# A change to a kernel

A Trainium2 kernel in raw Bass. Each change is traced through the code before it is run; then its result is given, and at the end why.

## The inputs

From the reference program:

~~~python
kernel_name = 'mk_adj_resnorm_d1_adj_r2_b74223'
_drawn_inputs = setup_inputs
def setup_inputs(seed: int=0):
    np.random.seed(seed)
    _w = jnp.asarray
    def _rec_inputs():
        import jax
        import jax.numpy as jnp
        _gk = jax.random.key(seed)
        x = -0.000125 + 0.9999 * jax.random.normal(jax.random.fold_in(_gk, 1), (16, 512, 512), jnp.float32)
        _a = jax.random.bernoulli(jax.random.fold_in(_gk, 2), 0.0078125, (16, 512, 512))
        _a = jnp.logical_or(_a, jnp.swapaxes(_a, -1, -2))
        _a = jnp.logical_or(_a, jnp.eye(512, dtype=bool))
        _af = _a.astype(jnp.float32)
        _af = _af * jax.random.uniform(jax.random.fold_in(_gk, 3), (16, 512, 512), jnp.float32, 0.05, 0.999994)
        adj = _af
        return (x, adj)
    x, adj = _rec_inputs()
    def _L0_gnn_setup():
        import jax, jax.numpy as jnp
        import numpy as np
        B, N, H, E = (64, 256, 512, 4)
        BN_EPS = 1e-05
        key = jax.random.key(seed)
        ks = jax.random.split(key, 6)
        x = jax.random.normal(ks[0], (B, N, H), dtype=jnp.float32)
        adj = jax.random.uniform(ks[1], (B, N, N), dtype=jnp.float32)
        stdv = 1.0 / np.sqrt(H)
        expert_w = jax.random.uniform(ks[2], (E, H, H), minval=-stdv, maxval=stdv, dtype=jnp.float32)
        r_std = 1.0 / np.sqrt(H)
        router_w = jax.random.uniform(ks[3], (H, E), minval=-r_std, maxval=r_std, dtype=jnp.float32)
        router_b = jax.random.uniform(ks[4], (E,), minval=-r_std, maxval=r_std, dtype=jnp.float32)
        bn_gamma = jnp.ones((E, H), dtype=jnp.float32)
        bn_beta = jnp.zeros((E, H), dtype=jnp.float32)
        return {'x': x, 'adj': adj, 'router_w': router_w, 'router_b': router_b, 'expert_w': expert_w, 'bn_gamma': bn_gamma, 'bn_beta': bn_beta}
    _L0_gnn_all = _L0_gnn_setup()
    _L0_gnn_in = {k: v for k, v in _L0_gnn_all.items() if k in ('router_w', 'router_b', 'expert_w', 'bn_gamma', 'bn_beta')}
    del _L0_gnn_all
    return {'x': x, 'adj': adj, 'L0_gnn_router_w': _L0_gnn_in['router_w'], 'L0_gnn_router_b': _L0_gnn_in['router_b'], 'L0_gnn_expert_w': _L0_gnn_in['expert_w'], 'L0_gnn_bn_gamma': _L0_gnn_in['bn_gamma'], 'L0_gnn_bn_beta': _L0_gnn_in['bn_beta']}
def setup_inputs(seed=0):
    import zlib
    import numpy as np
    out = dict(_drawn_inputs(seed))
    spreads = {'L0_gnn_bn_gamma': (1.0, 0.2), 'L0_gnn_bn_beta': (0.0, 0.1)}
    factors = {}
    for name, (base, spread) in spreads.items():
        noise = np.random.default_rng([zlib.crc32(name.encode()), seed]).standard_normal(out[name].shape)
        drawn = base * np.exp(spread * noise) if base else spread * noise
        out[name] = jnp.asarray(drawn.astype(out[name].dtype))
    for name, factor in factors.items():
        out[name] = (out[name] * factor).astype(out[name].dtype)
    return out
~~~

## The kernel

This version passes the check below. Lines that stand in the diff are not repeated here, as marked.

~~~python
from contextlib import ExitStack
import concourse.bass as bass
from concourse import mybir
P = 128
F32 = mybir.dt.float32
F32R = mybir.dt.float32r
I32 = mybir.dt.int32
ALU = mybir.AluOpType
ACT = mybir.ActivationFunctionType
AX_X = mybir.AxisListType.X
def build(nc, x, adj_t, w, router_wt, router_b, gamma, beta, out):
    B, N, H = x.shape
    E = w.shape[0]
    C = H // P
    SLOT = C * N
    LOADS = 4
    X0, OUT0, T0 = 0, 6, 6 + B
    SLOTS = T0 + 2
    BN_EPS = LN_EPS = 1e-5
    assert N == H == C * P
    x_by4 = x.rearrange("b (p c) h -> b p (c h)", c=C)
    adj_by4 = adj_t.rearrange("b (p c) n -> b p (c n)", c=C)
    w_v = w.rearrange("e (c p) k -> e p c k", p=P)
    x_rows = x.rearrange("b (c p) h -> b p c h", p=P)
    out_rows = out.rearrange("b (c p) h -> b p c h", p=P)
    with ExitStack() as ctx:
        def sb(name, shape, dt=F32):
            return ctx.enter_context(nc.sbuf_tensor(name, shape, dt))
        def sem(name):
            return ctx.enter_context(nc.semaphore(name))
        arena = sb("arena", [P, SLOTS * SLOT])
        base = nc.lookup_mloc("arena").addr
        def split_part(name, slot):
            return nc.alloc_sbuf_tensor_at(name, [P, C, N], F32R, offset=base + slot * SLOT * 4)
        xhi, xlo = split_part("xhi", 0), split_part("xlo", 1)
# ... lines 36 to 46 stand in the diff
        xsum = sb("xsum", [P, H])
        junk = sb("junk", [P, H])
        racc = sb("router_partial", [P, E])
        ones = sb("ones", [P, P])
        ident = sb("ident", [P, P])
        scores = sb("scores", [P, E])
        best = sb("best", [P, 1])
        rank = sb("rank", [P, E])
        high = sb("high", [P, 1])
        down = sb("down", [P, E])
        top1 = sb("top1", [P, B], I32)
        top1f = sb("top1f", [P, B])
        iota = sb("iota", [P, E])
        mask = sb("mask", [P, E, B])
        cnt = sb("cnt", [P, E])
        rcnt = sb("rcnt", [P, E])
        st6 = sb("bn_parts", [P, C, 6])
        half_sq = sb("half_sq", [P, C, 2])
        half_sum = sb("half_sum", [P, C, 2])
        mv = sb("sums_of_batch", [P, B, 2, C])
        tot = sb("expert_sums", [P, E, 2, C])
        avg = sb("expert_means", [P, E, 2, C])
        var = sb("expert_var", [P, E, C])
        std = sb("expert_std", [P, E, C])
# ... lines 71 to 87 stand in the diff
        xhi_done, ahi_done, whi_done, thi_done = sem("xhi_done"), sem("ahi_done"), sem("whi_done"), sem("thi_done")
        xlo_done, alo_done, wlo_done, tlo_done = sem("xlo_done"), sem("alo_done"), sem("wlo_done"), sem("tlo_done")
        xsum_step, xsum_done, racc_done = sem("xsum_step"), sem("xsum_done"), sem("racc_done")
        scores_done, scores_read = sem("scores_done"), sem("scores_read")
        best_done, rank_done, high_done, top1_done = sem("best_done"), sem("rank_done"), sem("high_done"), sem("top1_done")
        t_full = sem("t_full")
        t_used = sem("t_used")
        o_full = sem("o_full")
        o_kept = sem("o_kept")
        bn_done, half_step, mv_done = sem("bn_done"), sem("half_step"), sem("mv_done")
        coef_step = sem("coef_step")
        var_done, std_done = sem("var_done"), sem("std_done")
        coef_done = sem("coef_done")
        loaded_row = [sem(f"loaded_row{q}") for q in range(LOADS)]
        aff_v, aff_a = sem("aff_v"), sem("aff_a")
# ... lines 103 to 140 stand in the diff
                    j = j0 + q
# ... lines 142 to 192 stand in the diff
                    act.wait_ge(t_used, (C - 1) * (i - 1) + c + 1)
                elif not first:
                    act.wait_ge(o_full, C * i)
                nc.scalar.activation(thi[:, c, :], t_bank[c][:, :], ACT.Copy).then_inc(thi_done, 1)
            def keep(i):
                for c in range(C):
                    act.wait_ge(o_full, C * i + c + 1)
                    nc.scalar.activation(slot(OUT0 + i, c), o_bank[c][:, :], ACT.Copy).then_inc(o_kept, 1)
            def step(i, keeps=True, w=True, following=True, first=False):
                if keeps:
                    keep(i - 2)
                if w:
                    w_hi(i - 1, first=isinstance(i, int) and i == 1)
                if following:
                    x_hi(i + 1)
                t_hi(i, 0, first)
                if following:
# ... lines 210 to 224 stand in the diff
            def affine(j, q, first=False):
                if not first:
                    act.wait_ge(turned, C * (j - 1))
                for c in range(AFF_DVE, C):
# ... lines 229 to 234 stand in the diff
                    nc.scalar.activation(squares[c], slot(X0 + j, c), ACT.Square, bias=nm[q][:, c:c + 1],
                                         accum_out=ssq[q][:, c:c + 1]).then_inc(sq_done, 1)
                act.wait_ge(sq_done, C * (j + 1))
                if not (isinstance(j, int) and j < 2):
                    act.wait_ge(rs_done, j - 1)
                nc.scalar.activation(sd[q][:, :], ssq[q][:, :], ACT.Sqrt, bias=eps[:, 0:1],
                                     scale=1.0 / H).then_inc(sd_done, 1)
            act.wait_ge(coef_done, 1)
            affine(0, 0, first=True)
# ... lines 244 to 257 stand in the diff
            nc.vector.memset(eps[:, :], BN_EPS).then_inc(const_set, 1)
# ... lines 259 to 275 stand in the diff
                                        ALU.subtract).then_inc(tlo_done, 1)
            def route(i, first=False):
                if first:
                    dve.wait_ge(loaded_const, 64)
                else:
                    dve.wait_ge(scores_done, i)
                dve.wait_ge(xsum_done, i + 1)
                for e in range(E):
                    if e or not first:
# ... lines 285 to 297 stand in the diff
                dve.wait_ge(best_done, i + 1)
                nc.vector.scalar_tensor_tensor(rank[:, :], scores[:, :], best[:, 0:1], down[:, :], ALU.is_ge,
                                               ALU.mult).then_inc(rank_done, 1)
                dve.wait_ge(rank_done, i + 1)
                nc.vector.tensor_reduce(high[:, :], rank[:, :], AX_X, ALU.max).then_inc(high_done, 1)
                dve.wait_ge(high_done, i + 1)
                nc.vector.tensor_scalar(top1[:, bass.ds(i, 1)], high[:, :], -1.0, float(E), ALU.mult,
                                        ALU.add).then_inc(top1_done, 1)
            def bn(i, first=False):
                for c in range(C):
                    dve.wait_ge(o_kept, C * i + c + 1)
                    if not first and not c:
                        dve.wait_ge(mv_done, 2 * i)
                    nc.vector.bn_stats(st6[:, c, :], slot(OUT0 + i, c)).then_inc(bn_done, 1)
                m, v = (st6[:, :, :].rearrange("p c (h s) -> p c h s", h=2)[:, :, :, t] for t in (1, 2))
                dve.wait_ge(bn_done, C * (i + 1))
                nc.vector.tensor_tensor(half_sq[:, :, :], m, m, ALU.mult).then_inc(half_step, 1)
                nc.vector.tensor_tensor(mv[:, bass.ds(i, 1), 0].rearrange("p b c -> p (b c)"), m[:, :, 0], m[:, :, 1],
                                        ALU.add).then_inc(mv_done, 1)
                dve.wait_ge(half_step, 2 * i + 1)
                nc.vector.scalar_tensor_tensor(half_sum[:, :, :], half_sq[:, :, :], N / 2, v, ALU.mult,
                                               ALU.add).then_inc(half_step, 1)
# ... lines 320 to 331 stand in the diff
                if following:
                    a_lo(i + 1)
                t_lo(i, 1)
                t_lo(i, 2)
# ... lines 336 to 374 stand in the diff
            dve.wait_ge(std_done, 1)
            link(nc.vector.reciprocal(std[:, :, :], std[:, :, :]))
            link(nc.vector.tensor_tensor(ab[:, :, 0], std[:, :, :], gb[:, 0], ALU.mult))
            link(nc.vector.tensor_tensor(ab[:, :, 1], mean_e, ab[:, :, 0], ALU.mult))
            link(nc.vector.tensor_tensor(ab[:, :, 1], gb[:, 1], ab[:, :, 1], ALU.subtract))
            by_batch = prod.rearrange("p (s b e) -> p s b e", s=2 * C, b=B)
            link(nc.vector.tensor_tensor(
                by_batch,
                ab[:, :, :, :].rearrange("p e s c -> p (s c) e").unsqueeze(2).broadcast_to([P, 2 * C, B, E]),
                mask[:, :, :].rearrange("p e b -> p b e").unsqueeze(1).broadcast_to([P, 2 * C, B, E]), ALU.mult))
            nc.vector.tensor_reduce(abb[:, :, :, :].rearrange("p s c b -> p (s c) b"), by_batch, AX_X,
                                    ALU.add).then_inc(coef_done, 1)
            dve.wait_ge(coef_done, 1)
            def affine(j, q, first=False):
                if not first:
                    dve.wait_ge(turned, C * (j - 1))
                for c in range(AFF_DVE):
                    nc.vector.tensor_scalar(slot(T0 + q, c), slot(OUT0 + j, c), abb[:, 0, c, bass.ds(j, 1)],
                                            abb[:, 1, c, bass.ds(j, 1)], ALU.mult, ALU.add).then_inc(aff_v, 1)
            def rows(j, q, l):
                dve.wait_ge(loaded_row[l], (j - l) * (16 // LOADS) + 16)
                for c in range(C):
                    dve.wait_ge(turned, C * j + c + 1)
                    nc.vector.scalar_tensor_tensor(slot(X0 + j, c), bank[C * q + c][:, :], 0.0, slot(X0 + j, c), ALU.max,
# ... lines 399 to 411 stand in the diff
            affine(1, 1, first=True)
            rows(0, 0, 0)
            affine(2, 0)
            rows(1, 1, 1)
            final(0, 0)
            with dve.Fori(2, B - 5, 4) as j0:
                for u in range(4):
                    j, q = j0 + u, u % 2
                    affine(j + 1, 1 - q)
                    rows(j, q, (2 + u) % LOADS)
                    final(j - 1, 1 - q)
            affine(B - 1, 1)
            rows(B - 2, 0, (B - 2) % LOADS)
            final(B - 3, 1)
            rows(B - 1, 1, (B - 1) % LOADS)
            final(B - 2, 0)
            final(B - 1, 1)
        @block.tensor
        def _(pe):
            def product(dst, parts, start, stop):
                (shi, slo), (mhi, mlo) = parts
# ... lines 433 to 452 stand in the diff
                        mm = product(t_bank[h][:, :], ((xhi[:, m, cols], xlo[:, m, cols]), (ahi[:, m, :], alo[:, m, :])),
# ... lines 454 to 463 stand in the diff
                        mm = product(o_bank[k][:, :], ((whi[:, h, cols], wlo[:, h, cols]), (thi[:, h, :], tlo[:, h, :])),
                                     h == 0, h == C - 1)
                        if h == C - 1:
# ... lines 467 to 479 stand in the diff
                for n in range(C):
                    if not first:
                        pe.wait_ge(summed, C * (j - 2) + n + 1)
                    for k in range(C):
                        mm = nc.tensor.transpose(bank[C * q + n][:, k * P:(k + 1) * P],
                                                 arena[:, (T0 + q) * SLOT + k * N + n * P:][:, 0:P], ident[:, :])
                    mm.then_inc(turned, 1)
            pe.wait_ge(ident_set, 2)
            pe.wait_ge(o_kept, C * B)
            turn(0, 0, first=True)
            turn(1, 1, first=True)
            with pe.Fori(2, B - 1, 2) as j0:
                for q in range(2):
                    turn(j0 + q, q)
def kernel(x, adj, L0_gnn_router_w, L0_gnn_router_b, L0_gnn_expert_w, L0_gnn_bn_gamma, L0_gnn_bn_beta):
    import numpy as np
    import concourse.bacc as bacc
    from concourse import mybir as mb
    from concourse.bass_utils import run_bass_kernel_spmd
    E, H = L0_gnn_bn_gamma.shape
    layout = {
        "x": np.ascontiguousarray(x),
        "adj_t": np.ascontiguousarray(np.swapaxes(adj, 1, 2)),
        "w": np.ascontiguousarray(L0_gnn_expert_w),
        "router_wt": np.ascontiguousarray(np.transpose(L0_gnn_router_w)).reshape(-1),
        "router_b": np.ascontiguousarray(L0_gnn_router_b),
        "gamma": np.ascontiguousarray(np.transpose(np.reshape(L0_gnn_bn_gamma, (E, H // 128, 128)), (2, 0, 1))),
        "beta": np.ascontiguousarray(np.transpose(np.reshape(L0_gnn_bn_beta, (E, H // 128, 128)), (2, 0, 1))),
    }
    nc = bacc.Bacc("TRN2", target_bir_lowering=False, num_devices=1)
    aps = [nc.dram_tensor(f"{k}_dram", v.shape, mb.dt.float32, kind="ExternalInput").ap() for k, v in layout.items()]
    out = nc.dram_tensor("out_dram", layout["x"].shape, mb.dt.float32, kind="ExternalOutput").ap()
    build(nc, *aps, out)
    r = run_bass_kernel_spmd(nc, [{f"{k}_dram": v for k, v in layout.items()}], core_ids=[0])
    return r.results[0]["out_dram"]
~~~

## The check

Each version is built for the chip and then run in the instruction-level simulator with its race detector on. The run must end, and the outputs must be finite and agree with the reference within bounds. A version can fail by a data race, a semaphore race, a deadlock, NaN or inf, wrong values, a read of memory that it has not written, or a refusal by the build. The simulator fills memory that was never written with NaN and refuses most reads of bytes that still belong to an earlier tile. The race detector takes semaphore waits and drains, with what follows from them, as order. Queue order serves between TensorE's matmuls and transposes, except in the row-tile case below; on another engine it does not order a compute instruction's write after an earlier compute instruction's read, whatever the distance. It also counts as data races, when nothing orders them, two engines on one PSUM bank and 32-partition quadrant, reads included; two matmuls from different row tiles of one tiling mode into one bank and quadrant; and two Pool instructions in which different Q7 cores both read or both write the same 16 partitions, the cores being counted from each operand's start partition. A wait on an engine's compute instruction covers its earlier compute instructions. Most reads of SBUF or PSUM bytes last written under another tensor's name are refused, padding included.

## Change 1, to the kernel above

~~~diff
--- before.py
+++ after.py
@@ -36,11 +36,14 @@
         ahi, alo = split_part("ahi", 2), split_part("alo", 3)
         whi, wlo = split_part("whi", 4), split_part("wlo", 5)
         thi, tlo = split_part("thi", T0), split_part("tlo", T0 + 1)
+        xhi0, xlo0 = split_part("xhi0", OUT0), split_part("xlo0", OUT0 + 1)
+        ahi0, alo0 = split_part("ahi0", OUT0 + 2), split_part("alo0", OUT0 + 3)
+        whi_last, wlo_last = split_part("whi_last", 2), split_part("wlo_last", 3)
         def slot(s, c=None, n=1):
             if c is None:
                 return arena[:, bass.ds(s * SLOT, SLOT)]
             return arena[:, bass.ds(s * SLOT + c * N, n * N)]
-        x_stage, a_stage, w_stage = OUT0 + B - 2, OUT0 + B - 1, 5
+        x_stage, a_stage, w_stage, w_stage_last = OUT0 + B - 2, OUT0 + B - 1, 5, 3
         rw = sb("router_w_rows", [P, E, H])
         rb = sb("router_b_rows", [P, E])
         gb = sb("gamma_beta", [P, 2, E, C])
@@ -71,17 +74,18 @@
         ab = sb("scale_shift", [P, E, 2, C])
         abb = sb("scale_shift_of_batch", [P, 2, C, B])
         eps = sb("eps", [P, 1])
-        s1 = [sb(f"rowsum{q}", [P, C]) for q in range(2)]
-        nm = [sb(f"negmean{q}", [P, C]) for q in range(2)]
-        ssq = [sb(f"rowsq{q}", [P, C]) for q in range(2)]
-        sd = [sb(f"rowstd{q}", [P, C]) for q in range(2)]
-        rs = [sb(f"rowrstd{q}", [P, C]) for q in range(2)]
+        row_stats = sb("row_stats", [P, 6, 2, C])
+        s1, nm, ssq, sd, rs, nmr = ([row_stats[:, t, q] for q in range(2)] for t in range(6))
+        weight = xsum[:, 0:2 * E * B].rearrange("p (s e b) -> p s e b", s=2, e=E)
+        last_share = xsum[:, 2 * E * B:2 * E * (B + C)].rearrange("p (s e c) -> p s e c", s=2, e=E)
         prod = rw[:, 0, :]
         squares = [junk[:, :]] + [rw[:, e, :] for e in range(1, C)]
         bank = [ctx.enter_context(nc.psum_tensor(f"bank{i}", [P, 512], F32)) for i in range(8)]
         t_bank, o_bank = bank[:4], bank[4:]
         scores_ps = t_bank[C - 1]
         loaded_const = sem("loaded_const")
+        loaded_xc = [sem(f"loaded_x_chunk{c}") for c in range(C)]
+        loaded_ac = [sem(f"loaded_a_chunk{c}") for c in range(C)]
         loaded_x, loaded_a, loaded_w = sem("loaded_x"), sem("loaded_a"), sem("loaded_w")
         const_set = sem("const_set")
         ident_set = sem("ident_set")
@@ -103,38 +107,52 @@
         turned = sem("turned")
         summed = sem("summed")
         nm_done, sq_done, sd_done, rs_done = sem("nm_done"), sem("sq_done"), sem("sd_done"), sem("rs_done")
-        fin_done = sem("fin_done")
+        nmr_done = sem("nmr_done")
+        fin_done, fin_a = sem("fin_done"), sem("fin_a")
         stored = sem("stored")
         AFF_DVE = 2
         AFF_ACT = C - AFF_DVE
+        FIN_DVE = 3
+        FIN_ACT = C - FIN_DVE
         block = ctx.enter_context(nc.Block())
         @block.sync
         def _(sp):
-            def load_xa(i, first=False):
-                if not first:
-                    sp.wait_ge(xlo_done, i)
-                    sp.wait_ge(xsum_done, i)
+            def load_chunks(i):
+                for c in range(C):
+                    if i:
+                        sp.wait_ge(xlo_done, C * (i - 1) + c + 1)
+                        sp.wait_ge(xsum_done, i)
+                    sp.dma_start(slot(x_stage, c), x_by4[i, :, c * H:(c + 1) * H]).then_inc(loaded_xc[c], 16)
+                    if i:
+                        sp.wait_ge(alo_done, C * (i - 1) + c + 1)
+                    sp.dma_start(slot(a_stage, c), adj_by4[i, :, c * N:(c + 1) * N]).then_inc(loaded_ac[c], 16)
+            def load_xa(i):
+                sp.wait_ge(xlo_done, C * i)
+                sp.wait_ge(xsum_done, i)
                 sp.dma_start(slot(x_stage), x_by4[bass.ds(i, 1)].rearrange("b p f -> (b p) f")).then_inc(loaded_x, 16)
-                if not first:
-                    sp.wait_ge(alo_done, i)
+                sp.wait_ge(alo_done, C * i)
                 sp.dma_start(slot(a_stage), adj_by4[bass.ds(i, 1)].rearrange("b p f -> (b p) f")).then_inc(loaded_a, 16)
-            load_xa(0, first=True)
+            load_chunks(0)
             sp.dma_start(rw[:, :, :].rearrange("p e h -> p (e h)"), router_wt.partition_broadcast(P)).then_inc(loaded_const, 16)
             sp.dma_start(rb[:, :], router_b.partition_broadcast(P)).then_inc(loaded_const, 16)
             sp.dma_start(gb[:, 0], gamma).then_inc(loaded_const, 16)
             sp.dma_start(gb[:, 1], beta).then_inc(loaded_const, 16)
-            load_xa(1)
+            load_chunks(1)
             with sp.Fori(2, B) as i:
                 load_xa(i)
             def load_rows(j, q):
                 sp.dma_start(slot(X0 + j).rearrange("p (c h) -> p c h", c=C),
                              x_rows[bass.ds(j, 1)].rearrange("b p c h -> (b p) c h")).then_inc(loaded_row[q], 16)
             def store_rows(j):
-                sp.wait_ge(fin_done, C * (j + 1))
+                sp.wait_ge(fin_done, FIN_DVE * (j + 1))
+                sp.wait_ge(fin_a, FIN_ACT * (j + 1))
                 sp.dma_start(out_rows[bass.ds(j, 1)].rearrange("b p c h -> (b p) c h"),
                              slot(X0 + j).rearrange("p (c h) -> p c h", c=C)).then_inc(stored, 16)
             sp.wait_ge(t_full, C * B)
-            for j in range(LOADS):
+            for j in range(2):
+                load_rows(j, j)
+            sp.wait_ge(o_full, C * B)
+            for j in range(2, LOADS):
                 load_rows(j, j)
             with sp.Fori(0, B - 2 * LOADS + 1, LOADS) as j0:
                 for q in range(LOADS):
@@ -142,51 +160,77 @@
                     sp.wait_ge(summed, C * (j + 1))
                     load_rows(j + LOADS, q)
                     store_rows(j)
-            for j in range(B - LOADS, B):
+            for j in range(B - LOADS, B - 1):
                 store_rows(j)
-            sp.wait_ge(stored, 16 * B)
+            for h in range(2):
+                sp.wait_ge(fin_done, FIN_DVE * (B - 1) + (C // 2 if h == 0 else FIN_DVE))
+                if h:
+                    sp.wait_ge(fin_a, FIN_ACT * B)
+                cs = slice(h * C // 2, (h + 1) * C // 2)
+                sp.dma_start(out_rows[B - 1, :, cs, :],
+                             slot(X0 + B - 1).rearrange("p (c h) -> p c h", c=C)[:, cs, :]).then_inc(stored, 16)
+            sp.wait_ge(stored, 16 * (B + 1))
         @block.gpsimd
         def _(pool):
             nc.gpsimd.memset(ident[:, :], 0.0).then_inc(ident_set, 1)
             pool.wait_ge(ident_set, 1)
             nc.gpsimd.affine_select(out=ident[:, :], in_=ident[:, :], compare_op=ALU.not_equal, fill=1.0, base=0,
                                     pattern=[[-1, P]], channel_multiplier=1).then_inc(ident_set, 1)
-            def load_w(i, first=False):
+            def load_w(i, first=False, last=False):
                 pool.wait_ge(top1_done, i + 1)
-                if not first:
+                if last:
+                    pool.wait_ge(t_full, C * B)
+                elif not first:
                     pool.wait_ge(o_full, C * i)
                 e = pool.value_load(top1[0:1, bass.ds(i, 1)], min_val=0, max_val=E - 1)
-                pool.dma_start(slot(w_stage).rearrange("p (c k) -> p c k", c=C),
-                             w_v[bass.ds(e, 1)].rearrange("e p c k -> (e p) c k")).then_inc(loaded_w, 16)
-            def sum_x(i, first=False):
-                pool.wait_ge(loaded_x, 16 * (i + 1))
-                if not first:
+                pool.dma_start(slot(w_stage_last if last else w_stage).rearrange("p (c k) -> p c k", c=C),
+                               w_v[bass.ds(e, 1)].rearrange("e p c k -> (e p) c k")).then_inc(loaded_w, 16)
+            def sum_x(i, chunks=False):
+                if chunks:
+                    pool.wait_ge(loaded_xc[0], 16 * (i + 1))
+                    pool.wait_ge(loaded_xc[1], 16 * (i + 1))
+                else:
+                    pool.wait_ge(loaded_x, 16 * (i - 1))
+                if not (chunks and i == 0):
                     pool.wait_ge(racc_done, E * i)
                 nc.gpsimd.tensor_tensor(xsum[:, :], slot(x_stage, 0), slot(x_stage, 1), ALU.add).then_inc(xsum_step, 1)
                 for c in range(2, C):
+                    if chunks:
+                        pool.wait_ge(loaded_xc[c], 16 * (i + 1))
                     pool.wait_ge(xsum_step, (C - 2) * i + c - 1)
                     nc.gpsimd.tensor_tensor(xsum[:, :], xsum[:, :], slot(x_stage, c),
                                             ALU.add).then_inc(xsum_done if c == C - 1 else xsum_step, 1)
-            sum_x(0, first=True)
-            sum_x(1)
+            sum_x(0, chunks=True)
+            sum_x(1, chunks=True)
             load_w(0, first=True)
             with pool.Fori(1, B - 1) as i:
                 sum_x(i + 1)
                 load_w(i)
-            load_w(B - 1)
+            load_w(B - 1, last=True)
         @block.scalar
         def _(act):
-            def split_hi(dst, stage, loaded, used, used_at, done, i, first=False):
-                act.wait_ge(loaded, 16 * (i + 1))
-                if not first:
-                    act.wait_ge(used, used_at)
-                nc.scalar.activation(dst[:, :, :].rearrange("p c n -> p (c n)"), slot(stage), ACT.Copy).then_inc(done, 1)
-            def x_hi(i, first=False):
-                split_hi(xhi, x_stage, loaded_x, t_full, C * i, xhi_done, i, first)
-            def a_hi(i, first=False):
-                split_hi(ahi, a_stage, loaded_a, t_full, C * i, ahi_done, i, first)
-            def w_hi(i, first=False):
-                split_hi(whi, w_stage, loaded_w, o_full, C * i, whi_done, i, first)
+            def x_hi(i):
+                act.wait_ge(loaded_x, 16 * (i - 1))
+                act.wait_ge(t_full, C * i)
+                for c in range(C):
+                    nc.scalar.activation(xhi[:, c, :], slot(x_stage, c), ACT.Copy).then_inc(xhi_done, 1)
+            def a_hi(i):
+                act.wait_ge(loaded_a, 16 * (i - 1))
+                act.wait_ge(t_full, C * i)
+                for c in range(C):
+                    nc.scalar.activation(ahi[:, c, :], slot(a_stage, c), ACT.Copy).then_inc(ahi_done, 1)
+            def chunk_hi(i, c, x_part, a_part):
+                act.wait_ge(loaded_xc[c], 16 * (i + 1))
+                nc.scalar.activation(x_part[:, c, :], slot(x_stage, c), ACT.Copy).then_inc(xhi_done, 1)
+                act.wait_ge(loaded_ac[c], 16 * (i + 1))
+                nc.scalar.activation(a_part[:, c, :], slot(a_stage, c), ACT.Copy).then_inc(ahi_done, 1)
+            def w_hi(i, first=False, last=False):
+                act.wait_ge(loaded_w, 16 * (i + 1))
+                if not first and not last:
+                    act.wait_ge(o_full, C * i)
+                for c in range(C):
+                    nc.scalar.activation((whi_last if last else whi)[:, c, :], slot(w_stage_last if last else w_stage, c),
+                                         ACT.Copy).then_inc(whi_done, 1)
             def t_hi(i, c, first=False):
                 act.wait_ge(t_full, C * i + c + 1)
                 if not first and c < C - 1:
@@ -210,15 +254,21 @@
                     a_hi(i + 1)
                 for c in range(1, C):
                     t_hi(i, c, first)
-            x_hi(0, first=True)
-            a_hi(0, first=True)
-            step(0, keeps=False, w=False, first=True)
+            for c in range(C):
+                chunk_hi(0, c, xhi0, ahi0)
+            for c in range(C - 1):
+                chunk_hi(1, c, xhi, ahi)
+            t_hi(0, 0, first=True)
+            t_hi(0, 1, first=True)
+            chunk_hi(1, C - 1, xhi, ahi)
+            t_hi(0, 2, first=True)
+            t_hi(0, 3, first=True)
             step(1, keeps=False)
             with act.Fori(2, B - 1) as i:
                 step(i)
             step(B - 1, following=False)
             keep(B - 2)
-            w_hi(B - 1)
+            w_hi(B - 1, last=True)
             keep(B - 1)
             act.wait_ge(var_done, 1)
             nc.scalar.activation(std[:, :, :], var[:, :, :], ACT.Sqrt, bias=eps[:, 0:1]).then_inc(std_done, 1)
@@ -229,6 +279,11 @@
                     nc.scalar.activation(slot(T0 + q, c), slot(OUT0 + j, c), ACT.Identity,
                                          bias=abb[:, 1, c, bass.ds(j, 1)],
                                          scale=abb[:, 0, c, bass.ds(j, 1)]).then_inc(aff_a, 1)
+            def final(j, q):
+                act.wait_ge(nmr_done, j + 1)
+                for c in range(FIN_DVE, C):
+                    nc.scalar.activation(slot(X0 + j, c), slot(X0 + j, c), ACT.Identity, bias=nmr[q][:, c:c + 1],
+                                         scale=rs[q][:, c:c + 1]).then_inc(fin_a, 1)
             def rows(j, q):
                 act.wait_ge(nm_done, j + 1)
                 for c in range(C):
@@ -244,14 +299,19 @@
             affine(1, 1, first=True)
             rows(0, 0)
             affine(2, 0)
+            final(0, 0)
             rows(1, 1)
             with act.Fori(2, B - 3, 2) as j0:
                 for q in range(2):
                     affine(j0 + q + 1, 1 - q)
+                    final(j0 + q - 1, 1 - q)
                     rows(j0 + q, q)
             affine(B - 1, 1)
+            final(B - 3, 1)
             rows(B - 2, 0)
+            final(B - 2, 0)
             rows(B - 1, 1)
+            final(B - 1, 1)
         @block.vector
         def _(dve):
             nc.vector.memset(ones[:, :], 1.0).then_inc(const_set, 1)
@@ -259,17 +319,28 @@
             for e in range(E):
                 nc.vector.memset(iota[:, e:e + 1], float(e)).then_inc(const_set, 1)
                 nc.vector.memset(down[:, e:e + 1], float(E - e)).then_inc(const_set, 1)
-            def flat(t):
-                return t[:, :, :].rearrange("p c n -> p (c n)")
+            def lo(dst, src, hi, c):
+                return nc.vector.tensor_tensor(dst[:, c, :], slot(src, c), hi[:, c, :].bitcast(F32), ALU.subtract)
             def x_lo(i):
-                dve.wait_ge(xhi_done, i + 1)
-                nc.vector.tensor_tensor(flat(xlo), slot(x_stage), flat(xhi).bitcast(F32), ALU.subtract).then_inc(xlo_done, 1)
+                for c in range(C):
+                    dve.wait_ge(xhi_done, C * i + c + 1)
+                    lo(xlo, x_stage, xhi, c).then_inc(xlo_done, 1)
             def a_lo(i):
-                dve.wait_ge(ahi_done, i + 1)
-                nc.vector.tensor_tensor(flat(alo), slot(a_stage), flat(ahi).bitcast(F32), ALU.subtract).then_inc(alo_done, 1)
-            def w_lo(i):
-                dve.wait_ge(whi_done, i + 1)
-                nc.vector.tensor_tensor(flat(wlo), slot(w_stage), flat(whi).bitcast(F32), ALU.subtract).then_inc(wlo_done, 1)
+                for c in range(C):
+                    dve.wait_ge(ahi_done, C * i + c + 1)
+                    lo(alo, a_stage, ahi, c).then_inc(alo_done, 1)
+            def chunk_lo(i, c, x_parts, a_parts):
+                dve.wait_ge(xhi_done, C * i + c + 1)
+                lo(x_parts[1], x_stage, x_parts[0], c).then_inc(xlo_done, 1)
+                dve.wait_ge(ahi_done, C * i + c + 1)
+                lo(a_parts[1], a_stage, a_parts[0], c).then_inc(alo_done, 1)
+            def w_lo(i, last=False):
+                for c in range(C):
+                    dve.wait_ge(whi_done, C * i + c + 1)
+                    if last:
+                        lo(wlo_last, w_stage_last, whi_last, c).then_inc(wlo_done, 1)
+                    else:
+                        lo(wlo, w_stage, whi, c).then_inc(wlo_done, 1)
             def t_lo(i, c):
                 dve.wait_ge(thi_done, C * i + c + 1)
                 nc.vector.tensor_tensor(tlo[:, c, :], t_bank[c][:, :], thi[:, c, :].bitcast(F32),
@@ -285,13 +356,13 @@
                         dve.wait_ge(racc_done, E * i + e)
                     nc.vector.tensor_tensor_reduce(junk[:, :], xsum[:, :], rw[:, e, :], 1.0, 0.0, ALU.mult, ALU.add,
                                                    racc[:, e:e + 1]).then_inc(racc_done, 1)
-            def pick(i, first=False):
+            def pick(i, first=False, bank=scores_ps):
                 dve.wait_ge(scores_done, i + 1)
                 if first:
                     dve.wait_ge(const_set, 2 + 2 * E)
                 else:
                     dve.wait_ge(top1_done, i)
-                nc.vector.scalar_tensor_tensor(scores[:, :], scores_ps[:, 0:E], 1.0 / N, rb[:, :], ALU.mult,
+                nc.vector.scalar_tensor_tensor(scores[:, :], bank[:, 0:E], 1.0 / N, rb[:, :], ALU.mult,
                                                ALU.add).then_inc(scores_read, 1)
                 dve.wait_ge(scores_read, i + 1)
                 nc.vector.tensor_reduce(best[:, :], scores[:, :], AX_X, ALU.max).then_inc(best_done, 1)
@@ -320,12 +391,12 @@
                 dve.wait_ge(half_step, 2 * i + 2)
                 nc.vector.tensor_tensor(mv[:, bass.ds(i, 1), 1].rearrange("p b c -> p (b c)"), half_sum[:, :, 0],
                                         half_sum[:, :, 1], ALU.add).then_inc(mv_done, 1)
-            def step(i, stats=True, w=True, following=True, first=False):
+            def step(i, stats=True, picks=True, following=True):
                 if stats:
                     bn(i - 2, first=isinstance(i, int) and i == 2)
-                if w:
-                    w_lo(i - 1)
-                pick(i, first)
+                if picks:
+                    pick(i)
+                w_lo(i - 1)
                 if following:
                     x_lo(i + 1)
                 t_lo(i, 0)
@@ -336,39 +407,54 @@
                 if following:
                     route(i + 1)
                 t_lo(i, 3)
-            x_lo(0)
-            a_lo(0)
+            for c in range(C):
+                chunk_lo(0, c, (xhi0, xlo0), (ahi0, alo0))
             route(0, first=True)
-            step(0, stats=False, w=False, first=True)
-            step(1, stats=False)
+            for c in range(C - 1):
+                chunk_lo(1, c, (xhi, xlo), (ahi, alo))
+            t_lo(0, 0)
+            t_lo(0, 1)
+            chunk_lo(1, C - 1, (xhi, xlo), (ahi, alo))
+            t_lo(0, 2)
+            t_lo(0, 3)
+            pick(0, first=True, bank=o_bank[0])
+            route(1)
+            pick(1, bank=o_bank[1])
+            step(1, stats=False, picks=False)
             step(2)
             with dve.Fori(3, B - 1) as i:
                 step(i)
             step(B - 1, following=False)
             bn(B - 2)
-            w_lo(B - 1)
+            w_lo(B - 1, last=True)
             count = [0]
             def link(ins):
                 count[0] += 1
                 ins.then_inc(coef_step, 1)
                 dve.wait_ge(coef_step, count[0])
             dve.wait_ge(top1_done, B)
+            dve.wait_ge(mv_done, 2 * (B - 1))
             link(nc.vector.tensor_copy(top1f[:, :], top1[:, :]))
             link(nc.vector.tensor_tensor(mask[:, :, :], iota[:, :].unsqueeze(2).broadcast_to([P, E, B]),
                                          top1f[:, :].unsqueeze(1).broadcast_to([P, E, B]), ALU.is_equal))
             link(nc.vector.tensor_reduce(cnt[:, :], mask[:, :, :], AX_X, ALU.add))
             link(nc.vector.tensor_scalar(cnt[:, :], cnt[:, :], 1.0, None, ALU.max))
             link(nc.vector.reciprocal(rcnt[:, :], cnt[:, :]))
+            for s, scale in enumerate((0.5, 1.0 / N)):
+                link(nc.vector.scalar_tensor_tensor(weight[:, s], mask[:, :, :], scale,
+                                                    rcnt[:, :].unsqueeze(2).broadcast_to([P, E, B]), ALU.mult, ALU.mult))
+            for s in range(2):
+                by_expert = prod[:, 0:E * C * (B - 1)].rearrange("p (e c b) -> p e c b", e=E, c=C)
+                link(nc.vector.tensor_tensor(
+                    by_expert, mv[:, 0:B - 1, s].rearrange("p b c -> p c b").unsqueeze(1).broadcast_to([P, E, C, B - 1]),
+                    weight[:, s, :, 0:B - 1].unsqueeze(2).broadcast_to([P, E, C, B - 1]), ALU.mult))
+                link(nc.vector.tensor_reduce(tot[:, :, s], by_expert, AX_X, ALU.add))
             bn(B - 1)
             dve.wait_ge(mv_done, 2 * B)
-            by_expert = prod.rearrange("p (e s b) -> p e s b", e=E, s=2 * C)
-            link(nc.vector.tensor_tensor(
-                by_expert, mv[:, :, :, :].rearrange("p b s c -> p (s c) b").unsqueeze(1).broadcast_to([P, E, 2 * C, B]),
-                mask[:, :, :].unsqueeze(2).broadcast_to([P, E, 2 * C, B]), ALU.mult))
-            link(nc.vector.tensor_reduce(tot[:, :, :, :].rearrange("p e s c -> p e (s c)"), by_expert, AX_X, ALU.add))
-            for s, scale in enumerate((0.5, 1.0 / N)):
-                link(nc.vector.scalar_tensor_tensor(avg[:, :, s], tot[:, :, s], scale,
-                                                    rcnt[:, :].unsqueeze(2).broadcast_to([P, E, C]), ALU.mult, ALU.mult))
+            for s in range(2):
+                link(nc.vector.tensor_tensor(last_share[:, s], mv[:, B - 1, s].unsqueeze(1).broadcast_to([P, E, C]),
+                                             weight[:, s, :, B - 1].unsqueeze(2).broadcast_to([P, E, C]), ALU.mult))
+                link(nc.vector.tensor_tensor(avg[:, :, s], tot[:, :, s], last_share[:, s], ALU.add))
             mean_e, sq_e = avg[:, :, 0], avg[:, :, 1]
             link(nc.vector.tensor_tensor(var[:, :, :], mean_e, mean_e, ALU.mult))
             nc.vector.tensor_tensor(var[:, :, :], sq_e, var[:, :, :], ALU.subtract).then_inc(var_done, 1)
@@ -399,13 +485,15 @@
                                                    ALU.add, accum_out=s1[q][:, c:c + 1]).then_inc(summed, 1)
                 dve.wait_ge(summed, C * (j + 1))
                 if not (isinstance(j, int) and j < 2):
-                    dve.wait_ge(fin_done, C * (j - 1))
+                    dve.wait_ge(fin_done, FIN_DVE * (j - 1))
+                    dve.wait_ge(fin_a, FIN_ACT * (j - 1))
                 nc.vector.tensor_scalar(nm[q][:, :], s1[q][:, :], -1.0 / H, None, ALU.mult).then_inc(nm_done, 1)
             def final(j, q):
                 dve.wait_ge(sd_done, j + 1)
                 nc.vector.reciprocal(rs[q][:, :], sd[q][:, :]).then_inc(rs_done, 1)
                 dve.wait_ge(rs_done, j + 1)
-                for c in range(C):
+                nc.vector.tensor_tensor(nmr[q][:, :], nm[q][:, :], rs[q][:, :], ALU.mult).then_inc(nmr_done, 1)
+                for c in range(FIN_DVE):
                     nc.vector.tensor_scalar(slot(X0 + j, c), slot(X0 + j, c), nm[q][:, c:c + 1], rs[q][:, c:c + 1],
                                             ALU.add, ALU.mult).then_inc(fin_done, 1)
             affine(0, 0, first=True)
@@ -433,20 +521,26 @@
                 nc.tensor.matmul(dst, shi, mhi, start=start, stop=False)
                 nc.tensor.matmul(dst, shi, mlo, start=False, stop=False)
                 return nc.tensor.matmul(dst, slo, mhi, start=False, stop=stop)
-            def aggregate(i, first=False):
-                pe.wait_ge(alo_done, i + 1)
+            def score(i, dst):
+                pe.wait_ge(racc_done, E * (i + 1))
+                nc.tensor.matmul(dst[:, 0:E], ones[:, :], racc[:, :], start=True, stop=True).then_inc(scores_done, 1)
+            def aggregate_0():
+                for m in range(C):
+                    pe.wait_ge(alo_done, m + 1)
+                    for h in range(C):
+                        cols = slice(h * P, (h + 1) * P)
+                        mm = product(t_bank[h][:, :], ((xhi0[:, m, cols], xlo0[:, m, cols]), (ahi0[:, m, :], alo0[:, m, :])),
+                                     m == 0, m == C - 1)
+                        if m == C - 1:
+                            mm.then_inc(t_full, 1)
+            def aggregate(i, scores=True):
+                pe.wait_ge(alo_done, C * (i + 1))
                 for h in range(C):
-                    if not first:
-                        pe.wait_ge(tlo_done, C * (i - 1) + h + 1)
-                    if h == 1:
-                        if not first:
-                            pe.wait_ge(tlo_done, C * i)
-                        else:
-                            pe.wait_ge(const_set, 1)
-                        pe.wait_ge(racc_done, E * (i + 1))
-                        nc.tensor.matmul(scores_ps[:, 0:E], ones[:, :], racc[:, :], start=True,
-                                         stop=True).then_inc(scores_done, 1)
-                    if h == C - 1:
+                    pe.wait_ge(tlo_done, C * (i - 1) + h + 1)
+                    if scores and h == 1:
+                        pe.wait_ge(tlo_done, C * i)
+                        score(i, scores_ps)
+                    if scores and h == C - 1:
                         pe.wait_ge(scores_read, i + 1)
                     for m in range(C):
                         cols = slice(h * P, (h + 1) * P)
@@ -454,10 +548,12 @@
                                      m == 0, m == C - 1)
                     mm.then_inc(t_full, 1)
             def project(i, first=False):
-                pe.wait_ge(wlo_done, i + 1)
-                if not first:
+                if first:
+                    pe.wait_ge(scores_read, 2)
+                else:
                     pe.wait_ge(o_kept, C * i)
                 for h in range(C):
+                    pe.wait_ge(wlo_done, C * i + h + 1)
                     pe.wait_ge(tlo_done, C * i + h + 1)
                     for k in range(C):
                         cols = slice(k * P, (k + 1) * P)
@@ -467,13 +563,24 @@
                             mm.then_inc(o_full, 1)
                     if h < C - 1:
                         mm.then_inc(t_used, 1)
-            aggregate(0, first=True)
-            aggregate(1)
+            aggregate_0()
+            pe.wait_ge(const_set, 1)
+            score(0, o_bank[0])
+            aggregate(1, scores=False)
+            score(1, o_bank[1])
             project(0, first=True)
             with pe.Fori(2, B) as i:
                 aggregate(i)
                 project(i - 1)
-            project(B - 1)
+            pe.wait_ge(wlo_done, C * B)
+            pe.wait_ge(tlo_done, C * B)
+            for k in range(C):
+                pe.wait_ge(o_kept, C * (B - 2) + k + 1)
+                for h in range(C):
+                    cols = slice(k * P, (k + 1) * P)
+                    mm = product(o_bank[k][:, :], ((whi_last[:, h, cols], wlo_last[:, h, cols]), (thi[:, h, :], tlo[:, h, :])),
+                                 h == 0, h == C - 1)
+                mm.then_inc(o_full, 1)
             def turn(j, q, first=False):
                 pe.wait_ge(aff_v, AFF_DVE * (j + 1))
                 pe.wait_ge(aff_a, AFF_ACT * (j + 1))
~~~

### Trace

**Step 1, hunks.**
- Aliases: `xhi0..alo0` at slots 6 to 9, `whi_last` at 2, `wlo_last` and `w_stage_last` at 3.
- `row_stats` replaces ten small tensors. `weight` and `last_share` alias `xsum`. New semaphores are `loaded_xc/ac`, `nmr_done`, `fin_a`.
- SP: chunked loads for i = 0, 1; row loads in two groups; the last store in halves.
- Pool: `load_w(last=True)` changes its waits; `sum_x` waits per chunk.
- ACT: per-chunk hi parts, a new start order, `final` for c = 3.
- DVE: per-chunk lo parts; `pick` ahead of `w_lo`; expert sums split into 15 batches plus one.
- PE: `aggregate_0`, scores 0 and 1 in `o_bank[0]` and `[1]`, last projection with k outermost.

Sizes: B=16, E=C=4, N=H=512, T0=22.

**Step 2, start of the loads.** Can chunk 0 of batch 1 overwrite data still needed? SP waits `xlo_done >= 1` and `xsum_done >= 1` for x, and `alo_done >= 1` for a. DVE waited on `xhi_done` or `ahi_done` first, so the ACT reads are behind it. Each `loaded_xc[c]` goes 16, 32, and its second DMA follows consumers of the first. `load_xa(2)` waits `xlo_done >= 8`, `xsum_done >= 2`, `alo_done >= 8`, and its 16 on `loaded_x` matches `16 * (i - 1)`.

**Step 3, start of PE.** `aggregate_0` waits `alo_done >= m + 1`; DVE issues xlo before alo, so both are covered. Four groups are open at once, one per bank, so no `start` clears another's bits. ACT fills `xhi` for batch 1 without waiting, since batch 0 reads `xhi0`. Score 0 goes to `o_bank[0]`, score 1 to `o_bank[1]`, and `project(0)` waits `scores_read >= 2` before writing either.

Is there a cycle? DVE `pick(0)` needs score 0, which needs `route(0)`, done earlier. `route(1)` waits `scores_done >= 1`, protecting `racc`. `pick(1)` needs score 1 after `aggregate(1)`, whose `tlo_done` needs end at 4. `load_w(0)` then has `top1_done >= 1`, so `w_hi(0)` and `w_lo(0)` proceed. No cycle.

**Step 4, middle trip, i = 5.** PE runs `aggregate(5)`, then `project(4)`. DVE runs `bn(3)`, `pick(5)`, `w_lo(4)`. `pick(5)` needs the score at h = 1, which needs `tlo_done >= 20` and `racc_done >= 24`, both from step 4. ACT supplies `keep(3)` before `w_hi(4)`. Moving `pick` ahead causes no cycle. It does remove one fact: `pick(i)` complete no longer means `w_lo(i-1)` complete.

**Step 5, memory of the last weight.** `load_w(15)` waits `t_full >= 64`, so `aggregate(15)` has read slots 2 and 3. The DMA writes slot 3 as `arena`, ACT reads it as `arena` and writes `whi_last`, and DVE subtracts in place into `wlo_last` after `whi_done`. Names and bytes agree. Rows 0 and 1 load into slots 0 and 1 after `t_full >= 64`; rows 2 and 3 after `o_full >= 64`.

**Step 6, the `loaded_w` semaphore.** Both weight loads increment `loaded_w`. `w_hi(14)` waits for 16·15 = 240 and `w_hi(15)` for 256. Does anything put load 15 after load 14's completion, or after that first wait?

The old `load_w(15)` waited `o_full >= 60`. Those increments come from `project(14)`, which needs `w_lo(14)`, hence `w_hi(14)`. The new branch skips that:
`if last: pool.wait_ge(t_full, C * B)`.

Remaining waits are `top1_done >= 16` and `t_full >= 64`.
- `top1_done` 16 is `pick(15)`. In DVE `step(15)` it follows `bn(13)` and precedes `w_lo(14)`. `bn(13)` needs `keep(13)`, which ACT issues before `w_hi(14)`.
- `t_full` 64 is the end of `aggregate(15)`. It needs `alo_done >= 64`, `tlo_done` up to 60, `racc_done >= 64`, `scores_read >= 16`, and PE's earlier `project(13)`. `t_lo(14)` and the parts of batch 15 come from `step(14)`. PE issues `project(14)` afterwards.

None of these contains `w_hi(14)` or the completion of load 14. Pool only issued load 14, after `o_full >= 56`, and does not wait for it.

**Step 7, can queue order close it?** Both DMAs are issued from GpSimd. The Trainium skill's page "DMA: Bandwidth & Descriptors" says that nothing orders DMAs across the 16 engines, and that with two in flight on one semaphore, the later one's early engine increments can fill the earlier one's count. Load 15's increments can thus help reach 240 while part of slot 5 is still stale. In ordinary timing, all of `aggregate(15)` lies between the two issues, so values would probably be right. Time is not order, and the wait at 240 can be met by different increments.

**Step 8, last projection.** PE waits `wlo_done >= 64`, `tlo_done >= 64` and `o_kept >= 56 + k + 1`, so bank k is evacuated before its start. ACT issues `keep(14)` before `w_hi(15)`. `o_full` then steps 61 to 64 for `keep(15)`. Sound.

**Step 9, expert sums.** `weight` takes 128 columns and `last_share` 32 of `xsum`'s 512. `top1_done >= 16` follows the last `racc_done`, hence the last read of `xsum` and `rw`. `prod` uses 240 columns, each reuse separated by `link`. `mv_done >= 30` covers batches 0 to 14. The average is tot + last share with the same factors, so the algebra is kept.

**Step 10, rows.** ACT `final(j-1)` waits `nmr_done >= j`, which follows ACT's own `rows(j-1)` through `sd_done`. DVE `rows(j)` waits `fin_a >= j - 1` before reusing `nm[q]`, and the later `rs` and `nmr` writes sit behind that. ACT's loop covers j = 2 to 13, finals 1 to 12, and the tail 13 to 15. `fin_a` ends at 16. The half stores wait 47 and 48 on `fin_done`, the second also `fin_a >= 16`; `stored` ends at 16·17. Nothing is left open here.

**Step 11, forecast.** Start, steady loop and tail hold. The one fault is the unordered pair of weight loads on `loaded_w` against ACT's wait for 240. It arises before the tail and on every schedule, since no wait chain orders it. A semaphore race is expected; a pass would require the detector to treat same-queue DMA completions as ordered.

Verdict before the run: it fails with a semaphore race (chance of passing: 15 in 100).

### Result

The version failed with a semaphore race.

~~~text
SemaphoreRace: Pool (I-376) increments semaphore 111:loaded_w from 240 to 256 and is not ordered after Activation (I-568)'s wait for it >= 240, which can be met by Pool (I-358) (incremented it to 240) and also by this update: on hardware the wait may pass after either.
~~~

## Trying a fix

Step 6 found this: I-358 is likely load 14, I-376 load 15, I-568 the wait in `w_hi(14)`. Load 15 must follow that wait; `whi_done >= C * (B - 1)` = 60 proves it at the shortened branch and keeps the early issue before `project(14)` ends.

~~~diff
--- before.py
+++ after.py
@@ -181,4 +181,5 @@
                 if last:
                     pool.wait_ge(t_full, C * B)
+                    pool.wait_ge(whi_done, C * (B - 1))
                 elif not first:
                     pool.wait_ge(o_full, C * i)
~~~

`whi_done` reaches 60 only with the last chunk of `w_hi(14)`, behind its wait for 240, so load 15 is ordered after that wait. ACT needs load 14, `keep(13)` and `o_full >= 56` there, none of which depends on load 15, so no cycle arises. Increments 61 to 64 come from `w_hi(15)`, behind load 15, so the new wait cannot race. The remaining risk is a second fault that the first one hid. Chance of passing: 88 in 100.

The patched version passed the check.

The pass confirms that the added wait orders load 15 and that the first fault hid no second one that the check finds; the patched version was not run on a chip. "Load 15 must follow that wait" is too strong: following the increments that the wait counts would also do. The patch cures the fault, but gives up load 15's overlap with `w_hi(14)`'s copies. A Pool wait for `loaded_w` 240 there would order less and still put load 15 after the increments that the wait counts (not run).

## Why change 1 failed

For a wait for at least a count, an uncounted increment is safe when it is ordered after the wait or after the increments that the wait counted; it races when it is after neither and can help to meet the wait before the counted ones have all landed. The message shows the first half; the second is how the race detector orders waits. Two things protected these lines: the `o_full` 60 wait, and DVE's `w_lo(i - 1)` before `pick(i)`, by which `top1_done` 16 implied `w_hi(14)`.

A chip is exposed too: `w_hi(14)` could read part of slot 5 stale, if load 14 is still in flight when load 15 is issued (not run).

The trace in hindsight. The forecast was right. Step 6 decided it, with the removed `o_full` wait and the count 16·15; step 4 had already noted that `pick(i)` no longer implies `w_lo(i-1)`, and step 7 brought the DMA rule. The result settles what step 11 left open: for this wait, the race detector does not take the semaphore increments of the two DMAs from the Pool queue as ordered by it. Step 7's "values would probably be right" is a guess about timing (not run). The patched version's pass agrees with steps 8 to 10, which had found the tail sound.

To carry over. When a DMA's wait is replaced so that it can be issued earlier, or its consumer is moved behind the signal that releases it, check that the remaining waits still put its semaphore increment after every earlier wait on that semaphore, or after the increments which that wait counts; a separate destination buffer does not do this.
